# A change to a kernel

A Trainium2 kernel in Tile. Each change is traced through the code before it is run; then its result is given, and at the end why.

## The inputs

From the reference program:

~~~python
kernel_name = 'mk_recurrent_d2_jaxref_r8_6fe09d'
~~~

The reference program's inputs, by name, type and shape:

~~~text
L0_attn_x: float32 [2, 512, 256]
L0_attn_norm_scale: float32 [256]
L0_attn_in_proj_w: float32 [256, 1284]
L0_attn_conv_weight: float32 [4, 512]
L0_attn_conv_bias: float32 [512]
L0_attn_A_log: float32 [4]
L0_attn_dt_bias: float32 [4]
L0_attn_D: float32 [512]
L0_attn_out_proj_w: float32 [512, 256]
L0_ffn_gate_w: float32 [8, 256]
L0_ffn_fc1_w: float32 [8, 704, 256]
L0_ffn_fc2_w: float32 [8, 704, 256]
L0_ffn_proj_w: float32 [8, 256, 704]
L1_attn_Wq: float32 [2048, 256]
L1_attn_Wk: float32 [512, 256]
L1_attn_Wv: float32 [512, 256]
L1_attn_Wo: float32 [256, 2048]
L1_ffn_gamma: float32 [256]
L1_ffn_beta: float32 [256]
L1_ffn_weight: float32 [256, 256]
L1_ffn_bias: float32 [256]
L1_ffn_alpha: float32 [256]
~~~

## The kernel

This version passes the check below. Parts that the changes do not touch are left out, as marked.

~~~python
from contextlib import ExitStack
import concourse.bass as bass
import concourse.tile as tile
from concourse import mybir
from concourse._compat import with_exitstack
from concourse.masks import make_identity
F32 = mybir.dt.float32
AF = mybir.ActivationFunctionType
ALU = mybir.AluOpType
AX = mybir.AxisListType
P = 128
B, T, C = 2, 512, 256
NT = B * T // P
TPB = T // P
KC = C // P
DI, NH = 512, 4
E, I = 8, 704
OWN = 2 * P
REST = 32
RPB = P // REST
RESTS = 2 * (B * T - OWN) // REST
BLK = 2 * E + RESTS // RPB
MANY = 3
PIECE = 512
PIECES = 9
WID1 = 4 * PIECE + 2 * 384
# ... lines 27 to 33 stand in the diff
_at = 0
for _n, _w in (
    ("norm", KC), ("convw", 16), ("convb", NH), ("D", NH), ("gamma", KC), ("beta", KC),
    ("alog", NH), ("dtb", NH), ("fbias", C), ("falpha", C),
):
    SM[_n] = (_at, _w)
    _at += _w
SMALL = _at
SOON = SM["fbias"][0]
@with_exitstack
def fused_kernel(
    ctx: ExitStack,
    tc: tile.TileContext,
    x: bass.AP,
    small: bass.AP,
    in_w: bass.AP,
    out_w: bass.AP,
    gate_w: bass.AP,
    moe: bass.AP,
    wq: bass.AP,
    wk: bass.AP,
    wv: bass.AP,
    wo: bass.AP,
    ffn_w: bass.AP,
    rope: bass.AP,
    out: bass.AP,
):
    nc = tc.nc
    V, S, G, PE = nc.vector, nc.scalar, nc.gpsimd, nc.tensor
    const = ctx.enter_context(tc.tile_pool(name="const", bufs=1))
    stat = ctx.enter_context(tc.tile_pool(name="stat", bufs=2))
    mem = ctx.enter_context(tc.tile_pool(name="mem", bufs=1))
    mctx, wctx = ExitStack(), ExitStack()
    mw = mctx.enter_context(tc.tile_pool(name="mwork", bufs=2))
    ep = wctx.enter_context(tc.tile_pool(name="experts", bufs=2, side="right"))
    rp = wctx.enter_context(tc.tile_pool(name="router", bufs=1, side="right"))
    dram = ctx.enter_context(tc.tile_pool(name="dram", bufs=1, space=bass.MemoryType.DRAM))
    pctx = ExitStack()
    psum = pctx.enter_context(tc.tile_pool(name="psum", bufs=4, space=bass.MemoryType.PSUM))
    def bank_a():
        return psum.tile([P, 512], F32, tag="A", name="bank_a")
    def bank_b():
        return psum.tile([P, 512], F32, tag="B", name="bank_b")
    later, turns, written = [], [0], [0] * 8
    def bank(width=512):
        if not later:
            return bank_b()
# ... lines 81 to 85 left out
    x_sb = mem.tile([P, NT, C], F32, tag="x", name="x_sb")
    for t in range(NT):
        (nc.sync, nc.scalar)[t % 2].dma_start(x_sb[:, t, :], xv[:, t, :])
    sm = const.tile([P, SMALL], F32, tag="small", name="sm")
    nc.sync.dma_start(sm[:, :SOON], small[:, :SOON])
    w_z = mem.tile([P, KC, DI], F32, tag="w_z", name="w_z")
    w_in = mem.tile([P, KC, in_w.shape[1] - DI], F32, tag="w_in", name="w_in")
    for k in range(KC):
        nc.sync.dma_start(w_in[:, k, :], in_w[k * P : (k + 1) * P, DI:])
    def par(name):
        a, w = SM[name]
        return sm[:, a : a + w]
    gw = const.tile([P, KC, QUARTER], F32, tag="gw", name="gw")
    nc.gpsimd.memset(gw, 0.0)
    nc.sync.dma_start(gw[:, :, :E], gate_w.rearrange("(k p) e -> p k e", p=P))
    for k in range(KC):
        nc.sync.dma_start(w_z[:, k, :], in_w[k * P : (k + 1) * P, :DI])
    nc.sync.dma_start(sm[:, SOON:], small[:, SOON:])
    eps = {1e-5: const.tile([P, 1], F32, tag="eps", name="eps")}
    G.memset(eps[1e-5], 1e-5)
    warm = const.tile([P, 1], F32, tag="warm", name="warm")
    S.activation(warm, eps[1e-5], AF.Sqrt)
    ident = const.tile([P, P], F32, tag="ident", name="ident")
    make_identity(nc, ident)
    ones = const.tile([P, P], F32, tag="ones", name="ones")
    G.memset(ones, 1.0)
    upper = const.tile([P, P], F32, tag="upper", name="upper")
    G.memset(upper, 1.0)
    G.affine_select(out=upper, in_=upper, compare_op=ALU.is_ge, fill=0.0, base=0,
                    pattern=[[1, P]], channel_multiplier=-1)
    negm = const.tile([P, P], F32, tag="negm", name="negm")
    G.memset(negm, 0.0)
    G.affine_select(out=negm, in_=negm, compare_op=ALU.is_ge, fill=NEG, base=0,
                    pattern=[[1, P]], channel_multiplier=-1)
    cmask = const.tile([P, 2, T], F32, tag="cmask", name="cmask")
    G.memset(cmask, 0.0)
    for o, part, base in ((0, slice(0, P), 0), (1, slice(0, P // 2), P // 2),
                          (1, slice(P // 2, P), 0)):
        G.affine_select(out=cmask[part, o, T - P :], in_=cmask[part, o, T - P :],
                        compare_op=ALU.is_ge, fill=NEG, base=base, pattern=[[-1, P]],
                        channel_multiplier=1)
    thr = const.tile([P, RESTS // 2], F32, tag="thr", name="thr")
    G.iota(thr, [[REST, RESTS // 2]], base=OWN, channel_multiplier=0,
           allow_small_or_imprecise_dtypes=True)
    blk = const.tile([P, BLK], F32, tag="blk", name="blk")
# ... lines 131 to 138 stand in the diff
    G.iota(beyond, [[-OWN, E]], base=(E - 1) * OWN, channel_multiplier=0,
           allow_small_or_imprecise_dtypes=True)
    rest = const.tile([P, RESTS], F32, tag="rest", name="rest")
    G.iota(rest, [[1, RESTS]], base=0, channel_multiplier=0, allow_small_or_imprecise_dtypes=True)
    prow = const.tile([P, PIECES], F32, tag="prow", name="prow")
    G.iota(prow, [[E * P, PIECES]], base=0, channel_multiplier=1,
           allow_small_or_imprecise_dtypes=True)
    rows = dram.tile([B * T, C], F32, tag="rows", name="rows")
    chosen = dram.tile([2 * B * T, C], F32, tag="chosen", name="chosen")
    first = const.tile([P, NT, E], F32, tag="first", name="first")
    for e in range(E):
        G.memset(first[:, :, e : e + 1], float(E - e))
    def root(var, e, name):
        n = var.shape[1]
        r = stat.tile([P, n], F32, tag="rs_r", bufs=4, name=f"{name}_r")
        S.activation(r, var, AF.Sqrt, bias=eps[e])
        v = stat.tile([P, n], F32, tag="rs_v", name=f"{name}_v")
        V.tensor_scalar(v, var, e, None, ALU.add)
        return r, v, name
    def roots(mv, name):
        var = mv[:, :, 1]
        v = stat.tile([P, 2 * TPB], F32, tag="rs_v2", name=f"{name}_v")
        V.tensor_scalar(v[:, :TPB], var, 1e-5, None, ALU.add)
        V.tensor_scalar(v[:, TPB:], var, 1.0 + 1e-6, 1e-11, ALU.mult, ALU.add)
        r = stat.tile([P, 2 * TPB], F32, tag="rs_r2", name=f"{name}_r")
        S.activation(r, v, AF.Sqrt)
        return r, v, name
    def rooted(rv):
        r, v, name = rv
        V.reciprocal(r, r)
        a = stat.tile([P, r.shape[1]], F32, tag=f"rs_a{r.shape[1]}", name=f"{name}_a")
        V.tensor_tensor(a, r, r, ALU.mult)
        V.tensor_tensor(a, a, v, ALU.mult)
        V.tensor_scalar(a, a, -0.5, 1.5, ALU.mult, ALU.add)
        V.tensor_tensor(r, r, a, ALU.mult)
        return r
    def moments(src, t, mv, name):
        st = stat.tile([P, 6], F32, tag="bn", name=f"{name}_bn{t}")
        V.bn_stats(st, src[:, t, :])
        V.bn_aggr(mv[:, t % mv.shape[1], :], st)
    def moments_of(b, name):
        return stat.tile([P, TPB, 2], F32, tag="mv", name=f"{name}_mv{b}")
# ... lines 181 to 190 left out
    def to_features(src, b, evacuate):
        for k in range(KC):
            ps = bank() if later else bank_a()
            for i in range(TPB):
                PE.transpose(ps[:, i * P : (i + 1) * P],
                             src[:, b * TPB + i, k * P : (k + 1) * P], ident)
            evacuate(k, ps)
    def batch(b):
        return slice(b * T, (b + 1) * T)
    w_out = mem.tile([P, NH, C], F32, tag="w_out", name="w_out")
    xn = mem.tile([P, NT, C], F32, tag="xn", name="xn")
    xT = mem.tile([P, KC, B * T], F32, tag="xT", name="xT")
    hn = mem.tile([P, NT, C], F32, tag="s0", name="hn")
    hT = [mem.tile([P, KC, T], F32, tag=f"hT{b}", name=f"hT{b}") for b in range(B)]
    gT = [mem.tile([P, NH, T], F32, tag=f"gT{b}", name=f"gT{b}") for b in range(B)]
    BC = mem.tile([P, 2, B * T], F32, tag="BC", name="BC")
# ... lines 207 to 209 left out
    def features(b, col, ps):
        for k in range(KC):
            w = w_z[:, k, col : col + P] if col < DI else w_in[:, k, col - DI : col - DI + P]
            PE.matmul(ps, lhsT=w, rhs=hT[b][:, k, :],
# ... lines 214 to 220 left out
    def routed(b):
# ... lines 222 to 224 left out
        to_features(xn, b, lambda k, ps: S.copy(xT[:, k, batch(b)], ps))
# ... lines 226 to 229 left out
    def narrow(weights, source):
        ps = bank_b()
        for g in range(GROUPS):
            for k in range(KC):
                PE.matmul(ps[g * QUARTER : (g + 1) * QUARTER, : 2 * P], lhsT=weights(k),
                          rhs=source(g, k), start=(k == 0), stop=(k == KC - 1))
        return ps
    def by_token(sb):
        ps = bank_b()
        for j in range(2):
            PE.transpose(ps[:, j * P : (j + 1) * P], sb[:, j * P : (j + 1) * P], ident)
# ... lines 241 to 243 left out
    def routed(b):
# ... lines 245 to 247 left out
        to_features(xn, b, lambda k, ps: S.copy(xT[:, k, batch(b)], ps))
# ... lines 249 to 251 left out
    def rt(name, shape, dtype=F32):
        return rp.tile([P, *shape], dtype, tag=name, name=name)
    def over(ap, *shape):
        return ap.to_broadcast([P, *shape])
    r = rt("r", [NT, E])
    chosen_by = rt("chosen_by", [2, NT, E])
    def top(n):
        name = str(n + 1)
        m = rt(f"m_{name}", [NT])
        V.tensor_reduce(m, r, AX.X, ALU.max)
        oh = chosen_by[:, n]
        V.tensor_tensor(oh, r, over(m.unsqueeze(2), NT, E), ALU.is_equal)
        V.tensor_tensor(oh, oh, first, ALU.mult)
        f = rt(f"f_{name}", [NT])
        V.tensor_reduce(f, oh, AX.X, ALU.max)
        V.tensor_tensor(oh, oh, over(f.unsqueeze(2), NT, E), ALU.is_equal)
        return m, oh
    sums = [rt(f"sums{i}", [4 + NT + 1, E]) for i in range(2)]
    for a in sums:
        G.memset(a, 0.0)
    both = rt("both", [1 + NT + 1, E])
    G.memset(both, 0.0)
    counted = NT * E, (NT + 1) * E
    nrest = [rt(f"nrest{i}", [4 + E]) for i in range(2)]
    for a in nrest:
        G.memset(a, 0.0)
    def wide(name, t):
        return mw.tile([P, NH, P], F32, tag=name, name=f"{name}{t}")
    def lent(tag, name, *shape):
        n = 1
        for d in shape:
            n *= d
        flat = mw.tile([P, NH, P], F32, tag=tag, name=name).rearrange("p h n -> p (h n)")[:, :n]
        if len(shape) == 1:
            return flat
        names = "abc"[: len(shape)]
        return flat.rearrange(f"p ({' '.join(names)}) -> p {' '.join(names)}",
                              **dict(zip(names, shape)))
    weights, by_expert = {}, moe.rearrange("(n e p) c -> e p n c", n=PIECES, p=P)
    def weights_of(e):
        w = ep.tile([P, WID1], F32, tag="w", name=f"w{e}")
        nc.sync.dma_start(w[:, : 4 * PIECE].rearrange("p (n c) -> p n c", n=4), by_expert[e, :, :4])
        nc.sync.dma_start(w[:, 4 * PIECE :].rearrange("p (n c) -> p n c", n=2),
                          by_expert[e, :, 4:6, :384])
        weights[e] = [w]
    def last_weights_of(e):
        wp = ep.tile([P, WID2], F32, tag="wp", name=f"wp{e}", bufs=1)
        nc.sync.dma_start(wp.rearrange("p (n c) -> p n c", n=3), by_expert[e, :, 6:])
        weights[e].append(wp)
    s0 = mem.tile([P, NT, C], F32, tag="s0", name="s0")
    ssmT = [mem.tile([P, NH, T], F32, tag=f"ssmT{b}", name=f"ssmT{b}") for b in range(B)]
    BT, CT = BC[:, 0, :], BC[:, 1, :]
    Btok = mem.tile([P, NT, P], F32, tag="Btok", name="Btok")
    dtr = mem.tile([P, NT, NH], F32, tag="dtr", name="dtr")
    pads = {}
    def conv_in(b, h):
        ps = features(b, DI + h * P, bank_b())
        pad = mw.tile([P, T + 3], F32, tag="pad", name=f"pad{b}_{h}", bufs=NH)
# ... lines 310 to 312 left out
    def convolved(b, h):
        pad = pads.pop((b, h))
        cv = mw.tile([P, T], F32, tag="cv", name=f"cv{b}_{h}")
# ... lines 316 to 322 left out
    def states_by_token(b):
        ps = bank_b()
        for i in range(TPB):
            t = b * TPB + i
            PE.transpose(ps[:, i * P : (i + 1) * P], BT[:, t * P : (t + 1) * P], ident)
        S.copy(Btok[:, b * TPB : (b + 1) * TPB, :].rearrange("p t n -> p (t n)"), ps)
    def small_tile(name):
        return mem.tile([P, NT * NH], F32, tag=name, name=name)
# ... lines 331 to 333 left out
    ab = mem.tile([P, NH], F32, tag="ab", name="ab")
    la = mem.tile([P, NT, NH], F32, tag="la", name="la")
    cum = mem.tile([P, NT, NH], F32, tag="cum", name="cum")
    def softplus(steps=[]):
        def all_steps():
            V.tensor_scalar(wq_, ea, 2.0, None, ALU.add)
            yield
            V.reciprocal(wq_, wq_)
            yield
            V.tensor_tensor(wq_, wq_, ea, ALU.mult)
            yield
            V.tensor_tensor(w2, wq_, wq_, ALU.mult)
            yield
            V.tensor_scalar(gg, w2, 1.0 / 15.0, None, ALU.mult)
            yield
            for n in (13, 11, 9, 7, 5, 3):
                V.scalar_tensor_tensor(gg, gg, 1.0 / n, w2, ALU.add, ALU.mult)
                yield
            V.scalar_tensor_tensor(gg, gg, 1.0, wq_, ALU.add, ALU.mult)
            yield
            V.tensor_scalar(w2, z, 0.0, None, ALU.max)
            yield
            V.scalar_tensor_tensor(dt, gg, 2.0, w2, ALU.mult, ALU.add)
            yield
            V.scalar_tensor_tensor(la, dt3, -1.0, ab.unsqueeze(1).to_broadcast([P, NT, NH]),
                                   ALU.mult, ALU.mult)
        return all_steps()
    def running_sums():
        ps = bank_b()
        PE.matmul(ps[:, : NT * NH], lhsT=upper, rhs=la.rearrange("p t h -> p (t h)"),
# ... lines 364 to 368 left out
    def spread(b, i0):
        t = b * TPB + i0
        rl = wide("rl", t)
        V.tensor_tensor(rl, upper.unsqueeze(1).to_broadcast([P, NH, P]),
                        la[:, t, :].unsqueeze(2).to_broadcast([P, NH, P]), ALU.mult)
        parts[t] = rl
    def decays(b, i0):
        t = b * TPB + i0
        ti = slice(i0 * P, (i0 + 1) * P)
        cps = bank_b()
        cumb = heads(cps)
        PE.matmul(cps, lhsT=ones, rhs=parts[t].rearrange("p h n -> p (h n)"), start=True, stop=True)
        ec = wide("ec", t)
        S.activation(ec, cumb, AF.Exp)
        xps = bank_b()
        for h in range(NH):
            PE.transpose(xps[:, h * P : (h + 1) * P], ssmT[b][:, h, ti], ident)
        L = wide("L", t)
        for h in range(NH):
            V.scalar_tensor_tensor(L[:, h, :], cumb[:, h, :], cum[:, t, h : h + 1], negm,
                                   ALU.subtract, ALU.add)
        dte = mw.tile([P, NH], F32, tag="dte", name=f"dte{t}")
        V.tensor_tensor(dte, cumb[:, :, P - 1], cum[:, t, :], ALU.subtract)
        S.activation(L, L, AF.Exp)
        S.activation(dte, dte, AF.Exp)
        xdt = wide("xdt", t)
        V.tensor_tensor(xdt, heads(xps), dt3[:, t, :].unsqueeze(2).to_broadcast([P, NH, P]),
                        ALU.mult)
        parts[t] = ec, L, xdt, dte
    def weighed(b, i0):
        t = b * TPB + i0
        tk = slice(t * P, (t + 1) * P)
        ec, L, xdt, dte = parts[t]
        cb = bank_b()
        PE.matmul(cb[:, :P], lhsT=BT[:, tk], rhs=CT[:, tk], start=True, stop=True)
        V.tensor_tensor(L, cb[:, :P].unsqueeze(1).to_broadcast([P, NH, P]), L, ALU.mult)
        cs = xe = None
        if i0 < TPB - 1:
            xe = wide("xe", t)
            V.tensor_tensor(xe, xdt, dte.unsqueeze(2).to_broadcast([P, NH, P]), ALU.mult)
        if i0 > 0:
            cs = wide("cs", t)
            V.tensor_tensor(cs, CT[:, tk].unsqueeze(1).to_broadcast([P, NH, P]), ec, ALU.mult)
        parts[t] = (ec, L, xdt, cs, xe)
    def outputs(b, i0):
        t = b * TPB + i0
        ec, L, xdt, cs, xe = parts[t]
        state = states[b]
        if xe is not None:
            sps = bank_b()
            PE.matmul(sps, lhsT=Btok[:, t, :], rhs=xe.rearrange("p h n -> p (h n)"),
                      start=True, stop=True)
            new = mw.tile([P, NH, P], F32, tag=f"state{b}", name=f"state{t}")
# ... lines 422 to 428 left out
        yps = bank_b()
        for h in range(NH):
            y = yps[:, h * P : (h + 1) * P]
            PE.matmul(y, lhsT=xdt[:, h, :], rhs=L[:, h, :], start=True, stop=state is None)
            if state is not None:
                PE.matmul(y, lhsT=state[:, h, :], rhs=cs[:, h, :], start=False, stop=True)
        parts[t] = yps
    held = []
    def passed(b, i0):
        t = b * TPB + i0
        ti = slice(i0 * P, (i0 + 1) * P)
        if b and not held:
            held.append(mem.tile([P, NH, T], F32, tag="xT", name="held"))
# ... lines 442 to 449 left out
    def projected_out(b, i0):
        ops = bank_b()
        for h in range(NH):
            PE.matmul(ops[:, :C], lhsT=parts[b * TPB + i0][:, h, :], rhs=w_out[:, h, :],
# ... lines 454 to 458 left out
    def rows_of(buf, src, at):
        G.indirect_dma_start(out=buf, out_offset=None, in_=src[:, :],
# ... lines 461 to 464 left out
    def returned(n, ps, name):
        o = ep.tile([P, C], F32, tag="o", name=f"o{name}")
        S.mul(o, ps, wt[:, n : n + 1])
        G.indirect_dma_start(out=chosen[:, :],
# ... lines 469 to 471 left out
    def gathered(e):
        xgs = [ep.tile([P, C], F32, tag=f"xg{i}", name=f"xg{e}_{i}", bufs=1) for i in halves_of]
# ... lines 474 to 476 left out
    def turned(e, xgs):
        ps = bank_a()
        for k in range(KC):
            for i in halves_of:
                a = k * OWN + i * P
                PE.transpose(ps[:, a : a + P], xgs[i][:, k * P : (k + 1) * P], ident)
# ... lines 483 to 485 left out
    def chunk_at(f, m, k):
        if m < 4:
            return (2 * f + k) * PIECE + m * P
        return 4 * PIECE + k * 384 + (0, 2)[f] * P if m == 4 else 4 * PIECE + k * 384 + P
    def hidden(hid, w, xgT, groups, name):
        def into(*chunks):
            ps = bank_a()
            for i, (f, m) in enumerate(chunks):
                for k in range(KC):
                    a = chunk_at(f, m, k)
                    PE.matmul(ps[:, i * OWN : (i + 1) * OWN], lhsT=w[:, a : a + P],
# ... lines 497 to 499 left out
        for m in groups:
            to = ep.tile([P, 2 * OWN], F32, tag="hid", name=f"hid{name}_{m}", bufs=4)
            hid.append(to)
            one = into((0, m), (0, m + 1))
            S.activation(to, one, AF.Silu)
            if m < 4:
                two = into((1, m), (1, m + 1))
                V.tensor_tensor(to, to, two, ALU.mult)
            else:
                two = into((1, m))
                V.tensor_tensor(to[: P // 2, OWN:], to[: P // 2, OWN:], one[P // 2 :, OWN:],
                                ALU.mult)
                V.tensor_tensor(to[:, :OWN], to[:, :OWN], two[:, :OWN], ALU.mult)
    def project(e, ws, hid):
        wp = ws[1]
        for i in halves_of:
            ps = bank_a()
            for j in range(6):
                a = j % 2 * OWN + i * P
                PE.matmul(ps[:, :C], lhsT=hid[j // 2][:, a : a + P], rhs=wp[:, j * C : (j + 1) * C],
                          start=(j == 0), stop=(j == 5))
            returned(2 * e + i, ps[:, :C], f"{e}_{i}")
    def within(b, i0):
        outputs(b, i0)
        passed(b, i0)
        if b == 0:
            gated(b, i0)
    def out_of(b, i0):
        projected_out(b, i0)
        scanned(b, i0)
    xgs, xgTs, hids = {}, {}, {}
    def expert_slots(e):
        xgs[e] = gathered(e)
    def expert_turned(e):
        xgTs[e] = turned(e, xgs.pop(e))
    def expert_hidden(e, *groups):
        hidden(hids.setdefault(e, []), weights[e][0], xgTs[e], groups, e)
    def expert_end(e):
        project(e, weights[e], hids.pop(e))
    def rests(q):
        n, held_by = 2 * E + q, {}
        def quarter(g):
            return slice(g * REST, (g + 1) * REST)
# ... lines 543 to 556 stand in the diff
        xgT = lent("state0", f"xgTr{q}", KC * P)
        V.tensor_copy(xgT, ps[:, : KC * P])
        hq = lent("yg", f"hr{q}_0", PIECE), lent("yg", f"hr{q}_1", I - PIECE)
        hqT = [mw.tile([P, T + 3], F32, tag="pad", name=f"hrT{q}_{i}", bufs=NH) for i in range(2)]
        G.memset(hqT[1][I % P :, P : 2 * P], 0.0)
        yield
        for f, width in ((0, PIECE), (1, PIECE), (2, 384)):
            ps = bank_b()
            for k in range(KC):
                buf = held_by.pop(2 * f + k)
                for g in range(RPB):
# ... lines 568 to 574 stand in the diff
                V.tensor_tensor(hq[0], hq[0], ps, ALU.mult)
            else:
                S.activation(hq[1], ps[:, : I - PIECE], AF.Silu)
                for a, b, w in ((0, 2 * P, P), (P, P + P // 2, P // 2)):
                    V.tensor_tensor(hq[1][:, a : a + w], hq[1][:, a : a + w], ps[:, b : b + w],
                                    ALU.mult)
            yield
        for a, b in ((0, 4), (4, 6)):
            ps = bank_b()
            for j in range(a, b):
                w, at = min(P, I - j * P), (j - a) * P
                PE.transpose(ps[:w, at : at + P], hq[j // 4][:, at : at + w], ident)
            if a == 0:
                V.tensor_copy(hqT[0][:, : 4 * P], ps)
            else:
                V.tensor_copy(hqT[1][:, :P], ps[:, :P])
                V.tensor_copy(hqT[1][: I % P, P : 2 * P], ps[: I % P, P : 2 * P])
        yield
        ps = bank_b()
        for i in range(6, PIECES):
            buf = held_by.pop(i)
            for j in range(2 * (i - 6), 2 * (i - 6) + 2):
                for g in range(RPB):
                    at = j % 4 * P + g * REST
                    PE.matmul(ps[quarter(g), :C], lhsT=hqT[j // 4][:, at : at + REST],
                              rhs=buf[:, g, j % 2 * C : (j % 2 + 1) * C],
                              start=(j == 0), stop=(j == 5))
            load(i + 2)
            if i + 1 < PIECES:
                yield
        returned(n, ps[:, :C], f"r{q}")
    def early_weights():
        w_k = mem.tile([P, KC, KV * HD], F32, tag="hT0", name="w_k")
        nc.sync.dma_start(w_k, wk.rearrange("(k p) n -> p k n", p=P))
        rw = mem.tile([P, 2 * T + KC * C], F32, tag="w_in", name="rw")
        nc.sync.dma_start(rw[:, : 2 * T].rearrange("p (n t) -> p n t", n=2), rope)
        nc.sync.dma_start(rw[:, 2 * T :].rearrange("p (o c) -> p o c", o=KC),
                          ffn_w.rearrange("(o p) c -> p o c", p=P))
# ... lines 613 to 618 stand in the diff
        begun = roots(mv[0], "ln00")
        moments(x_sb, TPB, mv[1], "ln0")
        r0 = rooted(begun)
        normed(hn, x_sb, range(TPB), mv[0], r0[:, TPB:])
        scaled(0)
        for t in range(TPB + 1, NT):
            moments(x_sb, t, mv[1], "ln0")
        begun = roots(mv[1], "ln01")
        normed(xn, x_sb, range(TPB), mv[0], r0)
        r1 = rooted(begun)
        normed(xn, x_sb, range(TPB, NT), mv[1], r1)
        normed(hn, x_sb, range(TPB, NT), mv[1], r1[:, TPB:])
        states_in(0, 0)
        states_in(0, 1)
        routed(0)
        routed(1)
        weights_of(0)
        last_weights_of(0)
        nc.sync.dma_start(w_out, out_w.rearrange("(h p) c -> p h c", p=P))
        weights_of(1)
        conv_in(0, 0)
        ps = narrow(lambda k: gw[:, k, :],
                    lambda g, k: xT[:, k, g * 2 * P : (g + 1) * 2 * P])
        lg = lent("rl", "lg", 2 * P)
        V.tensor_copy(lg, ps[:, : 2 * P])
        V.tensor_copy(in_pairs(r), by_token(lg)[..., :E])
        scaled(1)
        m1, oh1 = top(0)
        V.scalar_tensor_tensor(r, oh1, -3.0e38, r, ALU.mult, ALU.add)
        m2, oh2 = top(1)
        V.tensor_tensor(both[:, 1 : 1 + NT], oh1, oh2, ALU.add)
        ran = slice(4, 4 + NT)
        V.tensor_tensor(sums[0][:, ran], both[:, 1 : 1 + NT], both[:, :NT], ALU.add)
        V.tensor_tensor(sums[1][:, ran], sums[0][:, ran], sums[0][:, 2 : 2 + NT], ALU.add)
        V.tensor_tensor(sums[0][:, ran], sums[1][:, ran], sums[1][:, :NT], ALU.add)
        V.tensor_tensor(m2, m2, m1, ALU.subtract)
        conv_in(0, 1)
        ps = narrow(lambda k: w_in[:, k, o_dt - DI : o_dt - DI + QUARTER],
                    lambda g, k: hT[g // 2][:, k, g % 2 * 2 * P : (g % 2 + 1) * 2 * P])
        dts = lent("L", "dts", 2 * P)
        S.copy(dts, ps[:, : 2 * P])
        states_by_token(0)
        dps = by_token(dts)
        V.tensor_tensor(in_pairs(dtr), dps[..., :NH],
                        par("dtb").unsqueeze(1).unsqueeze(1).to_broadcast([P, GROUPS, 2, NH]),
                        ALU.add)
        ps = bank_b()
        PE.matmul(ps[:, : counted[1]], lhsT=upper, rhs=both[:, 1:].rearrange("p t e -> p (t e)"),
                  start=True, stop=False)
        PE.matmul(ps[:, : counted[1]], lhsT=ones,
                  rhs=sums[0][:, 3 : 4 + NT].rearrange("p t e -> p (t e)"),
                  start=False, stop=True)
        S.activation(m2, m2, AF.Exp)
        S.activation(ab, par("alog"), AF.Exp)
        S.activation(ea, z, AF.Abs)
        S.activation(ea, ea, AF.Exp, scale=-1.0)
        states_in(1, 0)
        rank = rt("rank", [NT, E])
        V.tensor_tensor(rank.rearrange("p t e -> p (t e)"), ps[:, : counted[0]],
                        both[:, 1 : 1 + NT].rearrange("p t e -> p (t e)"), ALU.subtract)
        over_thr = lent("xe", "over_thr", E, RESTS // 2)
        V.tensor_tensor(over_thr, over(ps[:, counted[0] : counted[1]].unsqueeze(2), E, RESTS // 2),
                        over(thr.unsqueeze(1), E, RESTS // 2), ALU.is_gt)
        V.tensor_reduce(nrest[0][:, 4:], over_thr, AX.X, ALU.add)
        V.tensor_tensor(nrest[1][:, 4:], nrest[0][:, 4:], nrest[0][:, 3 : 3 + E], ALU.add)
        V.tensor_tensor(nrest[0][:, 4:], nrest[1][:, 4:], nrest[1][:, 2 : 2 + E], ALU.add)
        V.tensor_tensor(nrest[1][:, 4:], nrest[0][:, 4:], nrest[0][:, :E], ALU.add)
        ends, to_rest = nrest[1][:, 4:], rt("to_rest", [E])
        V.scalar_tensor_tensor(to_rest, nrest[1][:, 3 : 3 + E], float(REST), beyond, ALU.mult, ALU.add)
        at = rt("at", [NT, E])
        V.scalar_tensor_tensor(at, rank, float(OWN), over(to_rest.unsqueeze(1), NT, E),
                               ALU.is_ge, ALU.mult)
        V.tensor_tensor(rank, rank, over(begin.unsqueeze(1), NT, E), ALU.add)
        V.tensor_tensor(at, at, rank, ALU.add)
        ohp = rt("ohp", [2, NT, E])
        V.tensor_tensor(ohp, chosen_by, over(at.unsqueeze(1), 2, NT, E), ALU.mult)
        sl, bl = rt("sl", [2 * NT]), rt("bl", [2 * NT])
        V.tensor_reduce(sl, ohp.rearrange("p n t e -> p (n t) e"), AX.X, ALU.add)
        V.tensor_scalar(bl, sl, 1.0 / P, (1.0 - P) / (2 * P), ALU.mult, ALU.add)
        V.tensor_scalar(bl, bl, ROUND, None, ALU.add)
        V.tensor_scalar(bl, bl, ROUND, None, ALU.subtract)
        V.scalar_tensor_tensor(sl, bl, -float(P), sl, ALU.mult, ALU.add)
        states_in(1, 1)
        conv_in(0, 2)
# ... lines 703 to 738 stand in the diff
        V.tensor_scalar(tok, tokf, 0.0, None, ALU.max)
        expert_slots(0)
        res = rt("res", [BLK])
# ... lines 742 to 749 stand in the diff
        gates(0, (1,))
        running_sums()
        gates(0, (2,))
        expert_turned(0)
        expert_slots(1)
        spread(0, 0)
        gates(0, (3,))
        count = rt("count", [1], mybir.dt.int32)
        V.tensor_copy(count, ends[:, E - 1 : E])
        convolved(0, 1)
        expert_hidden(0, 0)
        convolved(0, 2)
        expert_hidden(0, 2)
        expert_turned(1)
# ... lines 764 to 769 stand in the diff
        expert_end(0)
        last_weights_of(1)
        weights_of(2)
        weighed(0, 0)
        decays(0, 1)
        expert_hidden(1, 2)
        expert_turned(2)
        expert_slots(3)
        weighed(0, 1)
        within(0, 0)
        spread(0, 2)
        expert_hidden(1, 4)
        expert_hidden(2, 0)
        within(0, 1)
        decays(0, 2)
        expert_end(1)
        last_weights_of(2)
        weights_of(3)
        out_of(0, 0)
        weighed(0, 2)
        spread(0, 3)
        expert_hidden(2, 2)
        expert_turned(3)
        expert_slots(4)
        within(0, 2)
        expert_hidden(2, 4)
        decays(0, 3)
        out_of(0, 1)
        expert_hidden(3, 0)
        weighed(0, 3)
        expert_end(2)
        last_weights_of(3)
        weights_of(4)
        out_of(0, 2)
        conv_in(1, 0)
        within(0, 3)
        expert_hidden(3, 2)
        expert_turned(4)
        expert_slots(5)
        convolved(1, 0)
# ... lines 810 to 826 stand in the diff
        convolved(1, 2)
        w_k, cs_t, w_f = early_weights()
        expert_end(3)
        last_weights_of(4)
        weights_of(5)
        convolved(1, 3)
        spread(1, 0)
        expert_hidden(4, 2)
        decays(1, 0)
        expert_turned(5)
        expert_slots(6)
        expert_hidden(4, 4)
        next(few)
        weighed(1, 0)
        spread(1, 1)
        expert_hidden(5, 0)
        within(1, 0)
        expert_end(4)
        last_weights_of(5)
        weights_of(6)
        decays(1, 1)
        expert_hidden(5, 2)
        next(few)
        weighed(1, 1)
        expert_turned(6)
        expert_slots(7)
        expert_hidden(5, 4)
        within(1, 1)
        spread(1, 2)
        expert_hidden(6, 0)
        decays(1, 2)
        expert_end(5)
        last_weights_of(6)
        weights_of(7)
        next(few)
        weighed(1, 2)
        expert_hidden(6, 2)
        expert_turned(7)
        spread(1, 3)
# ... lines 866 to 873 stand in the diff
        next(few)
        weighed(1, 3)
        expert_hidden(7, 4)
        for _ in few:
            pass
    tc.no_sync_barrier()
    tc.mark_branch_hint_location("more", 0, engines=[mybir.EngineType.PE])
    expert_end(7)
    used = nc.values_load(count[0:1, 0:1], min_val=0, max_val=RESTS,
                          skip_runtime_bounds_check_because="a sum of ceilings of shares of 2 B T")
    def more(some):
        for q in some:
            for _ in rests(q):
                pass
    with tc.If(used > RPB, label="more"):
        more(range(1, MANY))
        with tc.If(used > MANY * RPB):
            more(range(MANY, RESTS // RPB))
    wctx.close()
    aw = ctx.enter_context(tc.tile_pool(name="awork", bufs=2, side="right"))
    w_q = aw.tile([P, KC, PAIRS * P], F32, tag="w_q", name="w_q", bufs=1)
    x1 = x_sb
    def fetched(b):
        y1 = aw.tile([P, TPB, C], F32, tag=f"pr{b}", name=f"y1_{b}")
        by_tile = chosen.rearrange("(s p) c -> p s c", p=P)
        for t in range(b * TPB, (b + 1) * TPB, 2):
            nc.sync.dma_start(xn[:, t : t + 2, :], by_tile[:, t : t + 2, :])
            (nc.sync if b else nc.scalar).dma_start(y1[:, t % TPB : t % TPB + 2, :], by_tile[:, NT + t : NT + t + 2, :])
        return y1
    def activated(b, y1):
        for i in range(TPB):
            y = xn[:, b * TPB + i, :]
            G.tensor_tensor(y, y, y1[:, i, :], ALU.add)
            S.activation(y, y, AF.Silu)
    def residual(t, mv):
        y = xn[:, t, :]
        V.tensor_tensor(y, y, s0[:, t, :], ALU.mult)
        V.tensor_tensor(x1[:, t, :], y, x_sb[:, t, :], ALU.add)
        moments(x1, t, mv, "ln1")
    x1T = mem.tile([P, KC, B * T], F32, tag="xT", name="x1T")
    def normed1(b, mv):
        normed(xn, x1, range(b * TPB, (b + 1) * TPB), mv, rooted(root(mv[:, :, 1], 1e-5, f"ln1{b}")))
    def features1(b):
        to_features(xn, b, lambda k, ps: S.copy(x1T[:, k, batch(b)], ps))
    def signs_of_weights():
        nmean = stat.tile([P, KC], F32, tag="nmean", name="nmean")
        V.tensor_reduce(nmean, w_f, AX.X, ALU.add)
# ... lines 921 to 923 left out
    def weights_of_signs():
        wsT = mem.tile([P, KC, C], F32, tag="w_out", name="wsT")
        for k in range(KC):
            ps = bank(C)
            for o in range(KC):
                PE.transpose(ps[:, o * P : (o + 1) * P], w_f[:, o, k * P : (k + 1) * P], ident)
            S.copy(wsT[:, k, :], ps[:, :C])
        return wsT
    def gate(t, aT, wsT, g1):
        ps = bank(C)
        i = t % TPB
        for k in range(KC):
            PE.matmul(ps[:, :C], lhsT=aT[:, k, i * P : (i + 1) * P], rhs=wsT[:, k, :],
# ... lines 937 to 940 left out
    def rotated(dst, ps, scale, name, between=None):
# ... lines 942 to 948 left out
    def projected(w, n, b):
        ps = bank()
        for k in range(KC):
            PE.matmul(ps, lhsT=w[:, k, n * P : (n + 1) * P], rhs=x1T[:, k, batch(b)],
# ... lines 953 to 955 left out
    def key(b, m):
        if m == 0:
            kT[b] = mem.tile([P, KV // 2, T], F32, tag=f"gT{b}", name=f"kT{b}")
        rotated(kT[b][:, m, :], projected(w_k, m, b), HD**-0.5, f"k{b}_{m}")
    def value(b, i):
        if i == 0:
            v_sb[b] = mem.tile([P, TPB, KV * HD], F32, tag=f"ssmT{b}", name=f"v{b}")
        t = b * TPB + i
        ps = bank()
        for k in range(KC):
            PE.matmul(ps, lhsT=x1T[:, k, t * P : (t + 1) * P], rhs=late_weights[0][:, k, :],
# ... lines 967 to 976 left out
    def query(b, c, between=None):
        q = aw.tile([P, T], F32, tag="q", name=f"q{b}_{c}")
        rotated(q, projected(w_q, c, b), 1.0, f"q{b}_{c}", between)
        return q
    last = TPB - 1
    def scores(b, c, q):
        m = c // 4
        w = dict(
            nmax=[aw.tile([P, TPB], F32, tag=f"nmax{hh}", name=f"nmax{b}_{c}_{hh}")
                  for hh in range(2)],
            den=aw.tile([P, 2, last], F32, tag="den0", name=f"den{b}_{c}_0"),
            den3=aw.tile([P, 2], F32, tag="den1", name=f"den{b}_{c}_1"),
            pr=[aw.tile([P, PACK], F32, tag=f"pr{hh}", name=f"pr{b}_{c}_{hh}")
                for hh in range(2)],
            ps={})
        for tiles in ((0, 1), (2,), (3,)):
            ready = written[turns[0] % 8], written[(turns[0] + 1) % 8]
            pss = [bank(sum(i + 1 for i in tiles) * P) for _ in range(2)]
            for i in tiles:
                a = sum((k + 1) * P for k in tiles if k < i)
                cols = slice(a, a + (i + 1) * P)
                w["ps"][i] = [p[:, cols] for p in pss]
                for part in range(2):
                    to = slice(part * HD, (part + 1) * HD)
                    for hh in range(2):
                        half = slice(hh * HD, (hh + 1) * HD)
                        n = 2 * i + (part ^ (i & 1))
                        full = (n + 1) * HD if ready[hh] >= cols.stop else (i + 1) * P
                        PE.matmul(pss[hh][to, a : a + full], lhsT=q[half, n * HD : (n + 1) * HD],
                                  rhs=kT[b][half, m, :full], start=True, stop=True)
        return w
    def span(i):
        return slice(row_at[i], row_at[i] + (i + 1) * P)
# ... lines 1010 to 1026 left out
    def transposes_begun(b, c):
        return [late.tile([P, PACK], F32, tag="pt", name=f"pt{b}_{c}_{hh}", bufs=3)
                for hh in range(2)]
    def transposed(pts, pr, n):
        for hh in range(2):
            ps = bank(widths[n])
            for (j, i), (bk, col) in place.items():
                if bk == n:
                    at = row_at[i] + j * P
                    PE.transpose(ps[:, col : col + P], pr[hh][:, at : at + P], ident)
            S.copy(pts[hh][:, bank_at[n] : bank_at[n] + widths[n]], ps[:, : widths[n]])
    def values(b, c, pts):
        pv = bank()
        for j in range(TPB):
# ... lines 1041 to 1043 left out
            for hh in range(2):
                g = 2 * (c // 4) + hh
                PE.matmul(pv[hh * HD : (hh + 1) * HD, j * P :],
# ... lines 1047 to 1050 left out
    def summed(ps, b, i, pairs):
        for c in pairs:
            PE.matmul(ps[:, :C], lhsT=oTs[b][:, c, i * P : (i + 1) * P],
# ... lines 1054 to 1062 left out
    def query_weights(n):
        at = slice(n * half_q, (n + 1) * half_q)
        nc.sync.dma_start(w_q[:, :, at], wq.rearrange("(k p) n -> p k n", p=P)[:, :, at])
    tc.no_sync_barrier()
    with tc.manual_schedule():
# ... lines 1068 to 1076 left out
        w_v = mem.tile([P, KC, KV * HD], F32, tag="hT1", name="w_v")
        nc.scalar.dma_start(w_v, wv.rearrange("(k p) n -> p k n", p=P))
        late_weights.append(w_v)
# ... lines 1080 to 1088 left out
        y1s.append(fetched(1))
# ... lines 1090 to 1095 left out
        mvs.append(moments_of(1, "ln1"))
# ... lines 1097 to 1100 left out
    psum2 = ctx.enter_context(
        tc.tile_pool(name="late_psum", bufs=1, space=bass.MemoryType.PSUM))
    later += [psum2.tile([P, 512], F32, tag=f"bank{i}", name=f"bank{i}") for i in range(8)]
    made, oTs = {}, {}
    def signs_in(b):
        mv = stat.tile([P, TPB, 2], F32, tag="mv2", name=f"ln2_mv{b}")
        for i in range(TPB):
            st = stat.tile([P, 6], F32, tag="bn", name=f"ln2_bn{b}_{i}")
# ... lines 1109 to 1118 left out
    def signs_of(b):
        aT = mem.tile([P, KC, T], F32, tag="Btok", name=f"aT{b}")
# ... lines 1121 to 1124 left out
    def gates1(*ts):
        if "g1" not in made:
            made["g1"] = mem.tile([P, NT, C], F32, tag="s0", name="g1")
        for t in ts:
            gate(t, made["aT"], made["wsT"], made["g1"])
    def projection_weights():
        made["w_o"] = []
        wv_o = wo.rearrange("(n p) c -> p n c", p=P)
        for i, tag in enumerate(("xn", "BC")):
            half = mem.tile([P, PAIRS // 2, C], F32, tag=tag, name=f"w_o{i}")
            nc.sync.dma_start(half, wv_o[:, i * PAIRS // 2 : (i + 1) * PAIRS // 2, :])
            made["w_o"].append(half)
# ... lines 1137 to 1170 left out
    with tc.manual_schedule():
        prev = done = None
        for n, (b, c) in enumerate(work):
# ... lines 1174 to 1182 left out
            def between():
                V.reciprocal(w["den"], w["den"])
# ... lines 1185 to 1188 left out
            for hh in range(2):
                for i in range(last):
                    normalised(w, i, hh, G)
# ... lines 1192 to 1204 left out
            V.reciprocal(w["den3"], w["den3"])
# ... lines 1206 to 1218 left out
        pss = [bank(C) for _ in range(2)]
# ... lines 1220 to 1233 left out
def kernel(**inputs):
# ... lines 1235 to 1257 left out
        at, w = SM[name]
        small[:, at : at + w] = v
    f1, f2 = (a[f"L0_ffn_{n}_w"].transpose(0, 2, 1) for n in ("fc1", "fc2"))
    front = PIECE + P
    mixed = np.concatenate((f1[..., PIECE:front], f1[..., front:], f2[..., front:],
                            f2[..., PIECE:front]), axis=2)
    moe = np.zeros((PIECES, E, P, PIECE), np.float32)
    for n, w in enumerate((f1, f2, mixed)):
        w = w[..., :PIECE].reshape(E, KC, P, -1).transpose(1, 0, 2, 3)
# ... lines 1267 to 1269 left out
    moe[6:] = proj.reshape(E, 3, 2, P, C).transpose(1, 0, 3, 2, 4).reshape(3, E, P, PIECE)
# ... lines 1271 to 1282 left out
    arrays = {
# ... lines 1284 to 1288 left out
        "moe": moe.reshape(PIECES * E * P, PIECE),
# ... lines 1290 to 1297 left out
    args = [
        nc.dram_tensor(f"in_{n}", v.shape, mybir.dt.from_np(v.dtype), kind="ExternalInput").ap()
        for n, v in arrays.items()
    ]
    args.append(nc.dram_tensor("out_x", (B * T, C), F32, kind="ExternalOutput").ap())
# ... lines 1303 to 1306 left out
~~~

## The check

Each version is built for the chip and then run in the instruction-level simulator with its race detector on. The run must end, and the outputs must be finite and agree with the reference within bounds. A version can fail by a data race, a semaphore race, a deadlock, NaN or inf, wrong values, a read of memory that it has not written, or a refusal by the build. The simulator fills memory that was never written with NaN and refuses most reads of bytes that still belong to an earlier tile. Tile gives a tile its slot at its first write; tiles of one tag take their slots in the order in which the code first writes them, while other ready work may be reordered; a deadlock over slots is found when the kernel is built.

## Change 1, to the kernel above

~~~diff
--- before.py
+++ after.py
@@ -27,7 +27,7 @@
 WID2 = 6 * C
 BIG = 4096.0
 ROUND = 12582912.0
-QUARTER = 32
+QUARTER, HALF = 32, 64
 PAIRS, KV, HD = 16, 8, 64
 NEG = -1.0e30
 SM = {}
@@ -131,8 +131,9 @@
     G.iota(blk, [[1, BLK]], base=0, channel_multiplier=0, allow_small_or_imprecise_dtypes=True)
     slot = const.tile([P, P], F32, tag="slot", name="slot")
     G.iota(slot, [[1, P]], base=0, channel_multiplier=0, allow_small_or_imprecise_dtypes=True)
-    token = const.tile([P, 2 * NT], F32, tag="token", name="token")
-    G.iota(token, [[P, 2 * NT]], base=1, channel_multiplier=1, allow_small_or_imprecise_dtypes=True)
+    told = const.tile([P, 2, NT, 2], F32, tag="told", name="told")
+    G.iota(told.rearrange("p n t m -> p (n t) m")[:, :, 0], [[P, 2 * NT]], base=1,
+           channel_multiplier=1, allow_small_or_imprecise_dtypes=True)
     begin = const.tile([P, E], F32, tag="begin", name="begin")
     G.iota(begin, [[OWN, E]], base=0, channel_multiplier=0, allow_small_or_imprecise_dtypes=True)
     beyond = const.tile([P, E], F32, tag="beyond", name="beyond")
@@ -543,14 +544,19 @@
         def load(i):
             if i >= PIECES:
                 return
-            buf = mem.tile([P, RPB, PIECE], F32, tag=("gT0", "ssmT0")[i % 2], name=f"piece{q}_{i}")
+            tag = "xT" if q == i == 0 else ("ssmT0", "gT0")[i % 2]
+            buf = mem.tile([P, RPB, PIECE], F32, tag=tag, name=f"piece{q}_{i}")
             for g in range(RPB):
                 rows_of(buf[:, g, :], moe, wrow[:, RPB * q + g, i : i + 1])
             held_by[i] = buf
         xg = lent("state0", f"xgr{q}", C)
         slots(n, xg)
         load(0)
+        if q == 0:
+            yield
         load(1)
+        if q == 0:
+            load(2)
         ps = bank_b()
         for k in range(KC):
             PE.transpose(ps[:, k * P : (k + 1) * P], xg[:, k * P : (k + 1) * P], ident)
@@ -568,7 +574,8 @@
                     PE.matmul(ps[quarter(g), :width],
                               lhsT=xgT[:, k * P + g * REST : k * P + (g + 1) * REST],
                               rhs=buf[:, g, :width], start=(k == 0), stop=(k == KC - 1))
-                load(2 * f + k + 2)
+                if q + f + k > 0:
+                    load(2 * f + k + 2)
             if f == 0:
                 S.activation(hq[0], ps, AF.Silu)
             elif f == 1:
@@ -613,6 +620,9 @@
         return (w_k, rw[:, : 2 * T].rearrange("p (n t) -> p n t", n=2),
                 rw[:, 2 * T :].rearrange("p (o c) -> p o c", o=KC))
     with tc.manual_schedule():
+        ps = bank_b()
+        for _ in range(14):
+            PE.matmul(ps[:, :P], lhsT=ident, rhs=ident, start=True, stop=True)
         mv = [moments_of(b, "ln0") for b in range(B)]
         for t in range(TPB):
             moments(x_sb, t, mv[0], "ln0")
@@ -703,36 +713,45 @@
         conv_in(0, 3)
         states_by_token(1)
         ohb = lent("ec", "ohb", 2 * NT, BLK)
-        vals = [lent("cs", f"vals{n}", NT, 2, BLK) for n in range(2)]
+        vals = [lent("cs", f"vals{n}", NT, HALF) for n in range(2)]
+        ohs = {}
+        for c, n in ((0, 0), (0, 1), (1, 0), (1, 1)):
+            ohs[n, c] = mw.tile([P, TPB, P], F32, tag=("rl", "L")[n], name=f"ohs{n}_{c}")
+        def slots_of(n, c):
+            some = sl[:, n * NT + c * TPB : n * NT + (c + 1) * TPB]
+            V.tensor_tensor(ohs[n, c], over(slot.unsqueeze(1), TPB, P),
+                              over(some.unsqueeze(2), TPB, P), ALU.is_equal)
+        for n in range(2):
+            G.memset(vals[n][:, :, 2 * BLK :], 0.0)
         V.tensor_tensor(ohb, over(blk.unsqueeze(1), 2 * NT, BLK), over(bl.unsqueeze(2), 2 * NT, BLK),
                         ALU.is_equal)
-        p12 = rt("p12", [2, NT])
-        V.tensor_scalar(p12[:, 0], m2, 1.0, None, ALU.add)
-        V.reciprocal(p12[:, 0], p12[:, 0])
-        V.tensor_tensor(p12[:, 1], m2, p12[:, 0], ALU.mult)
+        V.tensor_scalar(told[:, 0, :, 1], m2, 1.0, None, ALU.add)
+        V.reciprocal(told[:, 0, :, 1], told[:, 0, :, 1])
+        V.tensor_tensor(told[:, 1, :, 1], m2, told[:, 0, :, 1], ALU.mult)
         for n in range(2):
-            some = slice(n * NT, (n + 1) * NT)
-            V.tensor_tensor(vals[n][:, :, 0], ohb[:, some],
-                            over(token[:, some].unsqueeze(2), NT, BLK), ALU.mult)
-            V.tensor_tensor(vals[n][:, :, 1], ohb[:, some], over(p12[:, n].unsqueeze(2), NT, BLK),
-                            ALU.mult)
-            ohss = []
-            for c in range(n * NT, (n + 1) * NT, TPB):
-                ohs = mw.tile([P, TPB, P], F32, tag=("rl", "L")[c // TPB % 2], name=f"ohs{c}")
-                V.tensor_tensor(ohs, over(slot.unsqueeze(1), TPB, P),
-                                over(sl[:, c : c + TPB].unsqueeze(2), TPB, P), ALU.is_equal)
-                ohss.append((c, ohs))
-            if n == 0:
-                tab = bank_b()
-            for c, ohs in ohss:
-                for i in range(TPB):
-                    PE.matmul(tab[:, : 2 * BLK], lhsT=ohs[:, i, :],
-                              rhs=vals[n][:, c % NT + i].rearrange("p m n -> p (m n)"),
-                              start=(c + i == 0), stop=(c + i == 2 * NT - 1))
+            V.tensor_tensor(vals[n][:, :, : 2 * BLK].rearrange("p t (m n) -> p t m n", m=2),
+                            ohb[:, n * NT : (n + 1) * NT].unsqueeze(2).to_broadcast(
+                                [P, NT, 2, BLK]),
+                            told[:, n].unsqueeze(3).to_broadcast([P, NT, 2, BLK]), ALU.mult)
+            slots_of(n, 0)
+        for n in range(2):
+            slots_of(n, 1)
+        ps = bank_b()
+        for t in range(NT):
+            for n in range(2):
+                PE.matmul(ps[n * HALF : (n + 1) * HALF, :P], lhsT=vals[n][:, t, :],
+                          rhs=ohs[n, t // TPB][:, t % TPB, :], start=(t == 0), stop=(t == NT - 1))
         plus = softplus()
         for _ in range(6):
             next(plus)
+        by_block = lent("xdt", "by_block", P)
+        V.tensor_copy(by_block, ps[:, :P])
         gates(0, (0,))
+        ps = bank_b()
+        PE.transpose(ps[:, :P], by_block, ident)
+        tab = rt("tab", [2 * BLK])
+        V.tensor_copy(tab, ps[:, : 2 * BLK])
+        V.tensor_tensor(tab, tab, ps[:, HALF : HALF + 2 * BLK], ALU.add)
         tokf, tok = rt("tokf", [BLK]), rt("tok", [BLK], mybir.dt.int32)
         V.tensor_scalar(tokf, tab[:, :BLK], float(B * T), -float(B * T), ALU.is_gt, ALU.mult)
         V.scalar_tensor_tensor(tokf, tab[:, :BLK], -1.0, tokf, ALU.add, ALU.add)
@@ -742,8 +761,7 @@
         V.tensor_scalar(res, tab[:, :BLK], 0.0, BIG, ALU.is_equal, ALU.mult)
         dest = rt("dest", [BLK], mybir.dt.int32)
         V.scalar_tensor_tensor(dest, tab[:, :BLK], -1.0, res, ALU.add, ALU.add)
-        wt = rt("wt", [BLK])
-        V.tensor_copy(wt, tab[:, BLK : 2 * BLK])
+        wt = tab[:, BLK:]
         for _ in plus:
             pass
         convolved(0, 0)
@@ -764,6 +782,16 @@
         convolved(0, 3)
         expert_hidden(0, 4)
         expert_slots(2)
+        past, er = lent("xdt", "past", RESTS, E), rt("er", [RESTS])
+        V.tensor_tensor(past, over(rest.unsqueeze(2), RESTS, E), over(ends.unsqueeze(1), RESTS, E),
+                        ALU.is_ge)
+        V.tensor_reduce(er, past, AX.X, ALU.add)
+        V.tensor_scalar(er, er, float(E - 1), float(P), ALU.min, ALU.mult)
+        wrow = rt("wrow", [RESTS, PIECES], mybir.dt.int32)
+        V.tensor_tensor(wrow, over(er.unsqueeze(2), RESTS, PIECES),
+                        over(prow.unsqueeze(1), RESTS, PIECES), ALU.add)
+        few = rests(0)
+        next(few)
         expert_hidden(1, 0)
         decays(0, 0)
         spread(0, 1)
@@ -810,17 +838,8 @@
         conv_in(1, 1)
         expert_hidden(3, 4)
         out_of(0, 3)
+        next(few)
         convolved(1, 1)
-        past, er = lent("xdt", "past", RESTS, E), rt("er", [RESTS])
-        V.tensor_tensor(past, over(rest.unsqueeze(2), RESTS, E), over(ends.unsqueeze(1), RESTS, E),
-                        ALU.is_ge)
-        V.tensor_reduce(er, past, AX.X, ALU.add)
-        V.tensor_scalar(er, er, float(E - 1), float(P), ALU.min, ALU.mult)
-        wrow = rt("wrow", [RESTS, PIECES], mybir.dt.int32)
-        V.tensor_tensor(wrow, over(er.unsqueeze(2), RESTS, PIECES),
-                        over(prow.unsqueeze(1), RESTS, PIECES), ALU.add)
-        few = rests(0)
-        next(few)
         expert_hidden(4, 0)
         conv_in(1, 2)
         conv_in(1, 3)
@@ -866,8 +885,8 @@
         expert_hidden(6, 4)
         next(few)
         expert_hidden(7, 0)
+        expert_end(6)
         next(few)
-        expert_end(6)
         last_weights_of(7)
         decays(1, 3)
         expert_hidden(7, 2)
~~~

### Trace

1. The diff, hunk by hunk.
 - Constants: `HALF = 64` is added.
 - `token` becomes `told` [P, 2, NT, 2], with the iota on its strided lane 0.
 - `rests`: piece tags become "xT" for q = i = 0, otherwise ssmT0/gT0 with parity swapped. A yield is added after `load(0)` for q == 0, `load(2)` is made early, and one later load is skipped.
 - Fourteen warm-up matmuls into one `bank_b`.
 - Routing table: `vals` in "cs", `ohs` in "rl"/"L", column-tiled matmuls into two 64-partition halves, `by_block` in "xdt", a transpose, and an SBUF `tab`.
 - `wt` becomes a slice of `tab`.
 - `past`, `er`, `wrow`, `few = rests(0)` and the first `next(few)` move from after `convolved(1, 1)` to after `expert_slots(2)`.
 - A second `next(few)` goes after `out_of(0, 3)`.
 - `expert_end(6)` and `next(few)` swap.

2. Warm-up. `PE.matmul(ps[:, :P], lhsT=ident, rhs=ident, start=True, stop=True)` reads `ident`, which `make_identity` wrote earlier. The bank is never read afterwards, so its tile is released after the last matmul. Every matmul starts afresh, and no NaN enters. Closed.

3. Sizes of the table. RESTS = 2·(1024 − 256)/32 = 48, and BLK = 16 + 48/4 = 28. 2·BLK = 56, which fits in HALF = 64. `vals[n]` is 8·64 = 512 elements, exactly one "cs" tile. Columns 56..63 are set to zero by the memset, and columns 0..55 by the product of `ohb` and `told`. Who writes `told`? Lane 0 comes from the iota (16 values, step P, base 1), and lane 1 from the `m2` lines for n = 0 and n = 1. All of it is written before the read.

4. Could the slots of "rl" and "L" run out? `ohs[0,0]` and `ohs[0,1]` share "rl", and `ohs[1,0]` and `ohs[1,1]` share "L", with bufs=2 each. `lg` (in rl) and `dts` (in L) were consumed by `by_token` beforehand. First writes come in the order (0,0), (1,0), (0,1), (1,1). `spread(0, 0)` takes "rl" only after the table's matmuls, so the tags suffice.

5. Accumulation in one bank. n = 0 writes partitions 0..63 and n = 1 writes 64..127, each with start at t = 0. The Trainium skill's page on PSUM says that a first matmul clears the bank only over the quadrants it writes, so the n = 1 start at t = 0 leaves partitions 0..63 alone. M = 64 at start partition 64 is an aligned column tile. Each half sums eight matmuls correctly.

6. Reading the table. `V.tensor_copy(by_block, ps[:, :P])`, then a transpose, then `tab` is copied from columns 0..55. Adding `ps[:, HALF : HALF + 2 * BLK]` takes one PSUM and one SBUF input, which is legal on VectorE. Columns 64..119 hold the second half. `wt = tab[:, BLK:]` has 28 columns, written before `returned` reads them. "xdt" is lent twice, to `by_block` and `past`. Both are consumed before later "xdt" tiles need a third slot. Closed.

7. The piece buffers of `rests(0)`. Piece 0 takes "xT" (4·512 = 2048 elements, equal to 2·1024). Its matmuls run in the third `next(few)`, after `expert_hidden(4, 4)`, and `held` takes "xT" in `within(1, 0)`, which comes later. Piece 1 goes to gT0 and piece 2 to ssmT0 at the second `next`, after `within(0, 3)` and `out_of(0, 3)`. For f = 0, k = 0 the load is skipped. At k = 1 `load(3)` takes gT0 after piece 1 was read. Then 2→4, 3→5, 4→6, 5→7 and 6→8 keep parity. Each buffer is loaded once and popped once. Closed.

8. Yields. The new yield is matched by the additional `next(few)`. The later calls reach f = 0, 1, 2, the transposes, i = 6 and i = 7, and the closing `for _ in few` drains the rest. `StopIteration` does not arise.

9. The other tile of the moved call. `xg = lent("state0", f"xgr{q}", C)`, then `slots(n, xg)`, now run at the first `next(few)`, before `decays(0, 0)`. `lent` calls `mw.tile(... tag=tag ...)`, and `mw` has bufs=2. The same tag is used by the scan: `new = mw.tile([P, NH, P], F32, tag=f"state{b}", name=f"state{t}")`, which for b = 0 is "state0". Do two slots cover all three users?

10. The tag by hand.
 - First `next(few)`: `slots` gathers into xgr0, which takes the first slot. Its reader is `PE.transpose(... xg[:, k * P : (k + 1) * P], ident)`. That stands after the new `yield`, so it is traced in the second `next(few)`, after `out_of(0, 3)`.
 - `within(0, 0)`: `xe` exists because i0 = 0 < 3, so state0 is written and takes the second slot.
 - `within(0, 1)`: `state = states[0]` is state0 and `xe` exists again, so `new` (state1) needs a slot. xgr0 is unread. state0 is still needed by `PE.matmul(y, lhsT=state[:, h, :], rhs=cs[:, h, :], ...)`.
 - state2 in `within(0, 2)` would need another.

11. Can a reordering free one slot before state1's first write? The body of the update, lines 422 to 428, is left out. A recurrence carries the old state into the new one. If that update reads state0 while producing state1, both are live together, and state0 cannot give its slot to state1. The other slot frees only when xgr0 is transposed. Those transposes write a `bank_b` tile, and tiles of tag "B" are first written in code order. Ahead of that bank stand those of `within(0, 2)`, `within(0, 3)` and `out_of(0, 1..3)`, whose values depend on state1 and state2. So state1 waits for xgr0's release, xgr0's release waits for a later B bank, and that bank waits for work that needs state1. The circle is closed.

12. Why the earlier order escaped. There the first `next(few)` came after `convolved(1, 1)`, when state0 to state2 were all finished, and xgr0 was transposed in the same call. The new yield lies between its write and its read, with the three scan states in between.

13. Swap of `expert_end(6)`. `hids[6]` and weights 6 are both complete by then, and the swap takes nothing from `few`. Harmless.

14. Weighing. The table rewrite, the xT/gT0/ssmT0 pieces and the yields hold. The tag "state0" has two slots for three tiles live at once: xgr0, state0 and state1. This does not depend on data or timing. The single reservation is the unseen body of the state update. The forecast is a cycle over slots, found when the kernel is built.

Verdict before the run: it deadlocks (chance of passing: 7 in 100).

### Result

The version deadlocked.

~~~text
DeadlockException: Deadlock detected!
Tile state1_846 (needed by I-847, InstTensorScalarPtr from kernel.py::427) is waiting for a slot of tag 'state0' of pool 'mwork' (bufs=2); all of that tag's slots are held by state0_804, xgr0_661.
Tile bank_b_915 (needed by I-916, InstMatmult from kernel.py::454) is waiting for a slot of tag 'B' of pool 'psum' (bufs=4); all of that tag's slots are held by bank_b_844, bank_b_851, bank_b_866, bank_b_870.
Tile wp3_1060 (needed by I-1061, InstDMACopy from kernel.py::300) is waiting for a slot of tag 'wp' of pool 'experts' (bufs=1); all of that tag's slots are held by wp2_910.
If the tiles on a line above must be live at the same time, raise bufs= for their tag or give some of them another tag.
  line 1322, in kernel: with tile.TileContext(nc) as tc:
~~~

## Trying a fix

Steps 9 to 11 found it: state1_846 waits for tag 'state0' (bufs=2), held by xgr0_661 and state0_804. The new `yield` strands xgr0. It needs a slot outside batch 0's scan; tag "state1" is idle until `within(1, 0)`.

~~~diff
--- before.py
+++ after.py
@@ -550,5 +550,5 @@
                 rows_of(buf[:, g, :], moe, wrow[:, RPB * q + g, i : i + 1])
             held_by[i] = buf
-        xg = lent("state0", f"xgr{q}", C)
+        xg = lent("state0" if q else "state1", f"xgr{q}", C)
         slots(n, xg)
         load(0)
~~~

xgr0 now leaves both "state0" slots to batch 0. Its transposes stand in the second `next(few)`, before batch 1 first writes tag "state1", so that tag never needs three slots. xgrT0 takes "state0" after batch 0's last outputs. No space is added. The risk is an unprinted user of "state1", or a fault in the table or piece loads that the deadlock hid; the printed order of "xT", "gT0", "ssmT0" and "pad" shows none. Chance of passing: 87 in 100.

The patched version passed the check.

The pass confirms that the early gather fits in tag "state1"; the patched version was not run on a chip. It cures the fault and keeps the early gather, the piece loads and the yield. "It needs a slot outside batch 0's scan" is too strong: by the count of slots, a third slot of "state0" would also break the cycle. It was not tried, and whether it fits in memory is not shown. The forecast's "xgrT0" is `xgTr{q}`. The printed code shows no other place to mend: for q above 0, no yield parts the gather from its transposes.

## Why change 1 failed

A tile keeps its slot from its first write until its last access, and tiles of one tag are first written in code order; this is Tile's stated behaviour. Before the change, the gather and the transposes that read it ran in one `next(few)`, after `out_of(0, 3)`, so the borrowed slot was never held across a state update of batch 0.

On a chip. The build stops while the instructions are being ordered, so no program exists and nothing reaches a chip.

On a chip. The build stops while the instructions are being ordered, so no program exists and nothing reaches a chip.

The trace in hindsight. Step 10 decided it by the count, and step 11 closed the cycle through the B banks. Step 11 left open whether the unprinted state update keeps the old state live; the message settles that the old state still holds its slot when the new one asks. Step 7 holds for `("ssmT0", "gT0")[i % 2]`, and so does step 12, since `xe` is None at i0 = 3. One detail of step 11 is false: the values of `out_of(0, 1)` do not depend on state1, because `outputs(0, 1)` reads `state = states[b]`, which is state0 there. The cycle stands without it, since `outputs(0, 2)` reads state1 and its banks come before the one for the transposes of xgr0. The message shows the B banks full sooner than step 11 expected: bank_b_915 belongs to `projected_out`, and by code order it is the bank of `out_of(0, 0)`. Its four holders are the banks of `within(0, 1)` and `decays(0, 2)`, and all of these stand ahead of the bank for the transposes. The patched version passed, so the table rewrite, the other piece buffers and the yields hid no second fault that the check finds.

To carry over. When a yield or a moved call separates the write of a tile borrowed under another user's tag from its last read, count against `bufs` how many tiles of that tag, the borrowed one included, must be live at once in between, and check whether the freeing read needs a resource queued behind those tiles.
